# A change to a kernel

A Trainium2 kernel in Tile. Each change is traced through the code before it is run; then its result is given, and at the end why.

## The inputs

The reference program's inputs, by name, type and shape:

~~~text
L0_attn_x: float32 [1, 2048, 256]
L0_attn_W_qkv: float32 [256, 768]
L0_attn_W_o: float32 [256, 256]
L0_ffn_w_gate_up: float32 [2048, 256]
L0_ffn_w_proj: float32 [256, 1024]
L1_attn_Wq: float32 [256, 256]
L1_attn_bq: float32 [256]
L1_attn_Wk: float32 [256, 256]
L1_attn_bk: float32 [256]
L1_attn_Wv: float32 [256, 256]
L1_attn_bv: float32 [256]
L1_attn_Wo: float32 [256, 256]
L1_attn_bo: float32 [256]
L1_ffn_w_gate: float32 [256, 1024]
L1_ffn_w_up: float32 [256, 1024]
L1_ffn_w_down: float32 [1024, 256]
~~~

## The kernel

This version passes the check below. Parts that the changes do not touch are left out, as marked.

~~~python
from collections import deque
from contextlib import ExitStack
import ml_dtypes
import numpy as np
import concourse.bass as bass
import concourse.tile as tile
from concourse import mybir
from concourse._compat import with_exitstack
from concourse.masks import make_identity
F32 = mybir.dt.float32
BF16 = mybir.dt.bfloat16
AF = mybir.ActivationFunctionType
ALU = mybir.AluOpType
AX = mybir.AxisListType
PSUM = bass.MemoryType.PSUM
P = 128
S = 2048
E = 256
DC = E // P
H = 16
D = E // H
SLOT = 32
G = 4
F = 1024
FC = F // P
CH = 512
NCH = S // CH
T = CH // P
ORDER = (1, 2, 3, 0)
HALF = 64
MASK = -1.0e30
RB = D
RM = D + 1
@with_exitstack
def macaron_kernel(ctx: ExitStack, tc: tile.TileContext, a, out):
    nc = tc.nc
    cpool = ctx.enter_context(tc.tile_pool(name="const", bufs=1))
    wpool = ctx.enter_context(tc.tile_pool(name="weights", bufs=1))
    xpool = ctx.enter_context(tc.tile_pool(name="x", bufs=1))
    ps2 = ctx.enter_context(tc.tile_pool(name="ps2", bufs=2, space=PSUM))
    ps3 = ctx.enter_context(tc.tile_pool(name="ps3", bufs=3, space=PSUM))
    ps1 = ctx.enter_context(tc.tile_pool(name="ps1", bufs=1, space=PSUM))
    def ps_pair(name):
        return ps2.tile([P, 2, CH], F32, tag="pair", name=name)
    def ps_one(name):
        return ps3.tile([P, CH], F32, tag="one", name=name)
    def ps_acc(name):
        return ps1.tile([P, CH], F32, tag="acc", name=name)
# ... lines 49 to 58 left out
    xs = [xpool.tile([P, DC, CH], F32, tag=f"x{c}", name=f"x{c}") for c in range(NCH)]
    xns = [xpool.tile([P, DC, CH], F32, tag=f"xn{c}", name=f"xn{c}") for c in range(NCH)]
    def load_x(c, engine):
        engine.dma_start(
            out=xs[c], in_=a["xT"][:, c * CH : (c + 1) * CH].rearrange("(dc p) s -> p dc s", p=P)
        )
    ident = cpool.tile([P, P], F32, name="ident")
    make_identity(nc, ident)
    mask_w = cpool.tile([P, CH], BF16, name="mask_w")
# ... lines 68 to 72 left out
    half_m = cpool.tile([P, P], BF16, name="half_m")
# ... lines 74 to 76 left out
    mean_m = cpool.tile([P, P], F32, name="mean_m")
    nc.vector.memset(mean_m, 1.0 / E)
    ones_m = cpool.tile([P, P], F32, name="ones_m")
    nc.vector.memset(ones_m, 1.0)
    eps_ln = cpool.tile([P, 1], F32, name="eps_ln")
    nc.vector.memset(eps_ln, 1e-5)
    eps_rms = cpool.tile([P, 1], F32, name="eps_rms")
    nc.vector.memset(eps_rms, 4 * float(np.finfo(np.float32).eps))
    lpool = ctx.enter_context(tc.tile_pool(name="ln", bufs=1))
    ffn0_scope = ExitStack()
    w0pool = ffn0_scope.enter_context(tc.tile_pool(name="weights0", bufs=1, side="right"))
    wgu0 = w0pool.tile([P, DC, 2 * F], F32, name="wgu0")
    wp0 = w0pool.tile([P, FC, E], F32, name="wp0")
    slope4 = w0pool.tile([P, H], F32, name="slope4")
    base4 = w0pool.tile([P, NCH, H], F32, name="base4")
    alibi = w0pool.tile([P, H, T * NCH], F32, name="alibi")
    jcol = w0pool.tile([P, S // P], F32, name="jcol")
    block_of = w0pool.tile([P, P], BF16, name="block_of")
    later_block = w0pool.tile([P, P], BF16, name="later_block")
    raw_scope = ExitStack()
    rp = raw_scope.enter_context(tc.tile_pool(name="quant_raw", bufs=6))
    qp = raw_scope.enter_context(tc.tile_pool(name="quant", bufs=3))
    def quantize(i):
        if i < 4 * DC:
            n, dc = (0, 2, 1, 3)[i // DC], i % DC
            raw = rp.tile([P, 512], F32, tag="raw", name=f"raw{i}")
            nc.sync.dma_start(
                out=raw, in_=a["w_gu0"][dc * P : (dc + 1) * P, n * 512 : (n + 1) * 512]
            )
            dst = wgu0[:, dc, n * 512 : (n + 1) * 512]
        else:
            n = i - 4 * DC
            raw = rp.tile([P, 2, E], F32, tag="raw", name=f"raw{i}")
            nc.sync.dma_start(
                out=raw,
                in_=a["w_p0"][n * 2 * P : (n + 1) * 2 * P, :].rearrange("(fc p) d -> p fc d", p=P),
            )
            raw = raw.rearrange("p f d -> p (f d)")
            dst = wp0[:, 2 * n : 2 * n + 2, :].rearrange("p f d -> p (f d)")
        wb = qp.tile([P, 512], BF16, tag="wb", name=f"wb{i}")
        nc.vector.tensor_copy(wb, raw)
        aw = qp.tile([P, 512], BF16, tag="aw", name=f"aw{i}")
        nc.scalar.activation(aw, wb, AF.Abs)
        sg = qp.tile([P, 512], BF16, tag="sg", name=f"sg{i}")
        nc.scalar.activation(sg, wb, AF.Sign)
        yield
        ps = ps_one(f"psq{i}")
        nc.tensor.matmul(ps, lhsT=half_m, rhs=aw, start=True, stop=True)
        yield
        sc = qp.tile([P, 512], BF16, tag="sc", name=f"sc{i}")
        nc.vector.tensor_scalar(sc, ps, 1.0 / 64.0, 1e-8, ALU.mult, ALU.max)
        big = qp.tile([P, 512], BF16, tag="big", name=f"big{i}")
        nc.vector.scalar_tensor_tensor(big, sc, 257.0 / 512.0, aw, ALU.mult, ALU.is_lt)
        q = qp.tile([P, 512], BF16, tag="q", name=f"q{i}")
        nc.vector.tensor_tensor(q, big, sg, ALU.mult)
        wh = qp.tile([P, 512], BF16, tag="wh", name=f"wh{i}")
        nc.vector.tensor_tensor(wh, q, sc, ALU.mult)
        df = qp.tile([P, 512], BF16, tag="df", name=f"df{i}")
        nc.vector.tensor_tensor(df, wh, wb, ALU.subtract)
        wq = qp.tile([P, 512], BF16, tag="wq", name=f"wq{i}")
        nc.gpsimd.tensor_tensor(wq, wb, df, ALU.add)
        nc.scalar.copy(dst, wq)
        yield
    def load_attn(layer):
        wqkv = wpool.tile([P, DC, 3 * E], F32, tag="wqkv", name=f"wqkv{layer}")
        nc.sync.dma_start(out=wqkv, in_=a[f"w_qkv{layer}"].rearrange("(dc p) f -> p dc f", p=P))
        wo = wpool.tile([P, G // 2, E], F32, tag="wo", name=f"wo{layer}")
        nc.sync.dma_start(out=wo, in_=a[f"w_o{layer}"].rearrange("(q p) d -> p q d", p=P))
        return wqkv, wo
    background = deque()
    held = deque()
    pending = [0] * NCH
    def draw(work):
        while work and next(work[0], "end") == "end":
            work.popleft()
    def pull():
        draw(background)
    def ready(c):
        while pending[c]:
            pull()
    def root(ps, eps, scale, name):
        tt = lpool.tile([P, CH // SLOT, SLOT], F32, tag="tt", name=f"tt_{name}")
        nc.vector.transpose(tt.rearrange("p b s -> p (b s)"), ps)
        r = lpool.tile([P, CH // SLOT], F32, tag="r", bufs=2, name=f"r_{name}")
        nc.scalar.activation(r, tt[:, :, 0], AF.Sqrt, bias=eps, scale=scale)
        return r
    def spread(r, name):
        nc.vector.reciprocal(r, r)
        sd = lpool.tile([P, CH], F32, tag="sd", bufs=2, name=f"sd_{name}")
        nc.vector.transpose(
            sd.rearrange("p (b s) -> p b s", s=SLOT),
            r.unsqueeze(2).to_broadcast([P, CH // SLOT, SLOT]),
        )
        return sd
    def layernorm(c, name):
        pending[c] += 1
        def pieces():
            x, xn = xs[c], xns[c]
            s = lpool.tile([P, CH], F32, tag="s", bufs=2, name=f"s_{name}")
            nc.gpsimd.tensor_tensor(s, x[:, 0, :], x[:, 1, :], ALU.add)
            yield
            pm = ps_one(f"pm_{name}")
            nc.tensor.matmul(pm, lhsT=mean_m, rhs=s, start=True, stop=True)
            xc = lpool.tile([P, DC, CH], F32, tag="xc", name=f"xc_{name}")
            nc.vector.tensor_tensor(
                xc, x, pm.unsqueeze(1).to_broadcast([P, DC, CH]), ALU.subtract
            )
            nc.scalar.activation(xn, xc, AF.Square)
            v = lpool.tile([P, CH], F32, tag="s", bufs=2, name=f"v_{name}")
            nc.gpsimd.tensor_tensor(v, xn[:, 0, :], xn[:, 1, :], ALU.add)
            yield
            pv = ps_one(f"pv_{name}")
            nc.tensor.matmul(pv, lhsT=mean_m, rhs=v, start=True, stop=True)
            r = root(pv, eps_ln, 1.0, f"ln_{name}")
            yield
            sd = spread(r, f"ln_{name}")
            for dc in range(DC):
                nc.gpsimd.tensor_tensor(xn[:, dc, :], xc[:, dc, :], sd, ALU.mult)
            pending[c] -= 1
            yield
        return pieces()
    def gate_up(xn, wgu, f, name):
        pg = ps_pair(f"pg_{name}")
        for half in range(2):
            for dc in range(DC):
                nc.tensor.matmul(
                    pg[:, half, :],
                    lhsT=wgu[:, dc, half * F + f * P : half * F + (f + 1) * P],
                    rhs=xn[:, dc, :],
                    start=dc == 0,
                    stop=dc == DC - 1,
                )
        return pg
    def down(po, h, w, dc, fs):
        for f in fs:
            nc.tensor.matmul(
                po,
                lhsT=w[:, f, dc * P : (dc + 1) * P],
                rhs=h[:, f, :],
                start=f == 0,
                stop=f == FC - 1,
            )
    def member(xn, wgu, f, to, hp, name):
        pg = gate_up(xn, wgu, f, f"{name}_{f}")
        sl = hp.tile([P, CH], F32, tag="sl", bufs=2, name=f"sl_{name}_{f}")
        nc.scalar.activation(sl, pg[:, 0, :], AF.Silu)
        nc.vector.tensor_tensor(to, sl, pg[:, 1, :], ALU.mult)
    def steps0(c, h, hp, name):
        ss = hp.tile([P, CH], F32, tag="ss", bufs=2, name=f"ss_{name}")
        for f in range(FC):
            member(xns[c], wgu0, f, h[:, f, :], hp, name)
            if f == 0:
                nc.gpsimd.tensor_tensor(ss, h[:, f, :], h[:, f, :], ALU.mult)
            else:
                sq = hp.tile([P, CH], F32, tag="sq", bufs=2, name=f"sq_{name}_{f}")
                nc.scalar.activation(sq, h[:, f, :], AF.Square)
                nc.gpsimd.tensor_tensor(ss, ss, sq, ALU.add)
            yield
        return ss
    def tail0(c, h, ss, hp, name):
        pss = ps_one(f"pss_{name}")
        nc.tensor.matmul(pss, lhsT=ones_m, rhs=ss, start=True, stop=True)
        r = root(pss, eps_rms, 4.0 / F, f"rms_{name}")
        yield
        inv = spread(r, f"rms_{name}")
        yield
        for dc in range(DC):
            po = ps_one(f"po_{name}_{dc}")
            down(po, h, wp0, dc, range(FC))
            y = hp.tile([P, CH], F32, tag="y", bufs=2, name=f"y_{name}_{dc}")
            nc.vector.tensor_tensor(y, po, inv, ALU.mult)
            nc.gpsimd.tensor_tensor(xs[c][:, dc, :], y, xs[c][:, dc, :], ALU.add)
            yield
    def steps1(c, h, hp, name, sparse):
        for q in range(FC // 4):
            hr = hp.tile([P, 4, CH], F32, tag="hr", bufs=2, name=f"hr_{name}_{q}")
            for r in range(4):
                member(xns[c], w1[0], 4 * q + r, hr[:, r, :], hp, name)
                if r == 3:
                    sparse.append(sparsify(h[:, 4 * q : 4 * q + 4, :], hr, hp, f"{name}_{q}"))
                yield
    def sparsify(h, hr, hp, name):
        ab = hp.tile([P, 4, CH], F32, tag="ab", bufs=1, name=f"ab_{name}")
        nc.scalar.activation(ab, hr, AF.Abs)
        ge = hp.tile([P, 6, CH], BF16, tag="ge", bufs=2, name=f"ge_{name}")
        at = 0
        for m in range(3):
            n = 3 - m
            nc.vector.tensor_tensor(
                ge[:, at : at + n, :],
                ab[:, m : m + 1, :].to_broadcast([P, n, CH]),
                ab[:, m + 1 : 4, :],
                ALU.is_ge,
            )
            at += n
            if m == 0:
                yield
        ct = hp.tile([P, 4, CH], BF16, tag="ct", bufs=2, name=f"ct_{name}")
        nc.gpsimd.tensor_tensor(ct[:, 0, :], ge[:, 0, :], ge[:, 1, :], ALU.add)
        nc.gpsimd.tensor_tensor(ct[:, 0, :], ct[:, 0, :], ge[:, 2, :], ALU.add)
        nc.gpsimd.tensor_tensor(ct[:, 1, :], ge[:, 0, :], ge[:, 3, :], ALU.subtract)
        nc.gpsimd.tensor_tensor(ct[:, 1, :], ct[:, 1, :], ge[:, 4, :], ALU.subtract)
        yield
        nc.vector.tensor_tensor(ct[:, 2:4, :], ge[:, 1:3, :], ge[:, 3:5, :], ALU.add)
        nc.vector.tensor_tensor(ct[:, 2, :], ct[:, 2, :], ge[:, 5, :], ALU.subtract)
        nc.vector.tensor_tensor(ct[:, 3, :], ct[:, 3, :], ge[:, 5, :], ALU.add)
        bounds = ((2.0, ALU.is_ge), (-1.0, ALU.is_le), (0.0, ALU.is_le), (1.0, ALU.is_le))
        for r in (2, 3, 0, 1):
            bound, op = bounds[r]
            nc.vector.scalar_tensor_tensor(h[:, r, :], ct[:, r, :], bound, hr[:, r, :], op, ALU.mult)
            if r == 2:
                yield
        yield
    def tail1(c, h, name, at_end):
        pos = [ps_acc(f"po_{name}_0"), ps_one(f"po_{name}_1")]
        for fs in (range(FC // 2), range(FC // 2, FC)) if at_end else (range(FC),):
            for dc in range(DC):
                down(pos[dc], h, w1[1], dc, fs)
                if fs[-1] == FC - 1:
                    nc.vector.scalar_tensor_tensor(
                        xs[c][:, dc, :], pos[dc], 0.5, xs[c][:, dc, :], ALU.mult, ALU.add
                    )
                yield
    def feed_forwards(stages):
        with tc.tile_pool(name=f"ffn_{stages[0][1]}", bufs=1) as hp:
            tail = None
            sparse = deque()
            for s, (kind, stage, order) in enumerate(stages):
                for c in order:
                    ready(c)
                    name = f"{stage}_{c}"
                    h = hp.tile([P, FC, CH], F32, tag="h", bufs=2, name=f"h_{name}")
                    if kind == 0:
                        work = steps0(c, h, hp, name)
                    else:
                        work = steps1(c, h, hp, name, sparse)
                    for f in range(FC):
                        next(work)
                        draw(sparse)
                        if tail and f in tail[0]:
                            next(tail[1])
                            if f == tail[0][-1]:
                                tail[2]()
                                tail = None
                        quantize_on()
                        pull()
                    def done(c=c, s=s):
                        if s == len(stages) - 1:
                            ending(c, stages[s][1])
                        else:
                            background.append(layernorm(c, f"{stages[s + 1][1]}_{c}"))
                    if kind == 0:
                        try:
                            next(work)
                        except StopIteration as end:
                            tail = ((0, 1, 2, 4), tail0(c, h, end.value, hp, name), done)
                    else:
                        last = s == len(stages) - 1 and c == order[-1]
                        tail = ((4, 5), tail1(c, h, name, last), done)
            for k, _ in enumerate(tail[1]):
                while k == 1 and sparse:
                    draw(sparse)
            tail[2]()
    def attention(layer, following):
        wqkv, wo = attn_w[layer]
        VW = D + 1
        with ExitStack() as st:
            kv = st.enter_context(tc.tile_pool(name=f"kv{layer}", bufs=1))
            ap = st.enter_context(tc.tile_pool(name=f"at{layer}", bufs=2))
            kT = [
                kv.tile([P, G, CH], F32, tag=f"kT{c}", name=f"kT{layer}_{c}") for c in range(NCH)
            ]
            va = [
                kv.tile([P, T, H * VW + SLOT - VW], F32, tag=f"va{c}", name=f"va{layer}_{c}")
                for c in range(NCH)
            ]
            qtok = [kv.tile([P, H, SLOT], F32, tag=f"qt{i}", name=f"qt{layer}_{i}") for i in range(2)]
            ktok = [kv.tile([P, H, SLOT], F32, tag=f"kt{i}", name=f"kt{layer}_{i}") for i in range(2)]
            more_q = [
                kv.tile([P, T, 4, SLOT], F32, tag=f"mq{i}", name=f"mq{layer}_{i}") for i in range(2)
# ... lines 357 to 369 left out
            nc.gpsimd.memset(va[3], 1.0)
            acc = ps_acc(f"pav{layer}")
            qTs = {}
            qMs = {}
            zts = {}
            zs = {}
            def project(c, t, lo, hi):
                pp = ps_one(f"pp{layer}_{c}_{t}_{lo}")[:, 0 : hi - lo]
                for dc in range(DC):
                    nc.tensor.matmul(
                        pp,
                        lhsT=xns[c][:, dc, t * P : (t + 1) * P],
                        rhs=wqkv[:, dc, lo:hi],
                        start=dc == 0,
                        stop=dc == DC - 1,
                    )
                return pp
            def rotate(pp, lo, tt, to, name):
                raw = ap.tile([P, H, D], F32, tag="rr", bufs=2, name=f"rr{name}")
                nc.vector.tensor_tensor(
                    raw,
                    pp.rearrange("p (h d) -> p h d", d=D),
                    b_qkv[:, lo : lo + E].rearrange("p (h d) -> p h d", d=D),
                    ALU.add,
                )
                turned = ap.tile([P, H, D], F32, tag="rs", bufs=1, name=f"rs{name}")
                for o in range(2):
                    nc.gpsimd.tensor_tensor(
                        turned[:, :, o::2],
                        raw[:, :, 1 - o :: 2],
                        sin_t[:, tt, o::2].unsqueeze(1).to_broadcast([P, H, D // 2]),
                        ALU.mult,
                    )
                nc.vector.tensor_tensor(
                    raw, raw, cos_t[:, tt, :].unsqueeze(1).to_broadcast([P, H, D]), ALU.mult
                )
                nc.gpsimd.tensor_tensor(to, raw, turned, ALU.add)
            def turn(tok, to, name):
                pt = ps_one(f"pt{name}").rearrange("p (g s) -> p g s", g=G)
                for g in range(G):
                    nc.tensor.transpose(
                        pt[:, g, :],
                        tok[:, 4 * g : 4 * g + 4, :].rearrange("p h s -> p (h s)"),
                        ident,
                    )
                nc.scalar.copy(to, pt)
            def prep_kv(c):
                ready(c)
                for t in range(T):
# ... lines 419 to 423 left out
                    if layer == 0:
                        nc.gpsimd.tensor_copy(
                            kt[:, :, RB], jcol[:, tt : tt + 1].to_broadcast([P, H])
                        )
                        nc.scalar.copy(
                            kt[:, :, 0:D], pp[:, 0:E].rearrange("p (h d) -> p h d", d=D)
                        )
                        nc.scalar.copy(vs, pv)
                    else:
                        rotate(pp[:, 0:E], E, tt, kt[:, :, 0:D], f"k{tt}")
                        nc.vector.tensor_tensor(
                            vs,
                            pv,
                            b_qkv[:, 2 * E :].rearrange("p (h d) -> p h d", d=D),
                            ALU.add,
                        )
                    yield
                    if t > 0:
                        turn(ktok[(tt - 1) % 2], kT[c][:, :, (t - 1) * P : t * P], f"k{layer}_{tt - 1}")
                        yield
                turn(kt, kT[c][:, :, (T - 1) * P :], f"k{layer}_{tt}")
                done.add(("kv", c))
                yield
            def prep_q(c):
                ready(c)
                qT = ap.tile([P, G, CH], F32, tag="qT", bufs=2, name=f"qT{layer}_{c}")
                qTs[c] = qT
                for t in range(T):
# ... lines 452 to 454 left out
                    if layer == 0:
                        nc.scalar.copy(qt[:, :, 0:D], pp.rearrange("p (h d) -> p h d", d=D))
                    else:
                        rotate(pp, 0, tt, qt[:, :, 0:D], f"q{tt}")
# ... lines 459 to 466 left out
            def mx_unit(n, t, kc, slots):
                c, g = divmod(n, G)
                if n not in mxs:
                    mxs[n] = ap.tile([P, T, 4, NCH], F32, tag="mx", name=f"mx{layer}_{n}")
                mx = mxs[n]
                w = (t + 1) * P if kc == c else CH
                for hh in slots:
# ... lines 474 to 486 left out
                    else:
                        junk = ap.tile(
# ... lines 489 to 500 left out
            def mx_end(n, k):
# ... lines 502 to 504 left out
                neg = ap.tile([P, T, 4], F32, tag="neg", name=f"neg{layer}_{n}")
# ... lines 506 to 524 left out
            def mx_turn(n, k):
                c, g = divmod(n, G)
                pt = ps_one(f"ptm{layer}_{n}")
                for t in range(T):
                    nc.tensor.transpose(
                        pt[:, t * P : (t + 1) * P],
                        more_q[k % 2][:, t, :, :].rearrange("p h s -> p (h s)"),
                        ident,
                    )
                qM = ap.tile([P, CH], F32, tag="qM", bufs=2, name=f"qM{layer}_{n}")
                nc.vector.tensor_tensor(qM, pt, qTs[c][:, g, :], ALU.add)
                qMs[n] = qM
            def st_pair(n, kb, hp):
                c, g = divmod(n, G)
                kc, t = divmod(kb, T)
# ... lines 540 to 552 left out
            def exp_pair(n, kb, hp, ps):
# ... lines 554 to 567 left out
                pT = ap.tile([P, 2, CH], F32, tag="pT", bufs=5, name=f"pT{layer}_{n}_{kb}_{hp}")
# ... lines 569 to 591 left out
                return pT
            def av_part(n, kb, pTs, part):
                c, g = divmod(n, G)
                kc, t = divmod(kb, T)
# ... lines 596 to 611 left out
            def divide(n, t):
                c, g = divmod(n, G)
                q, r = divmod(g, 2)
                if (c, q) not in zts:
                    zts[c, q] = ap.tile(
                        [P, CH // SLOT, SLOT], F32, tag="zt", name=f"zt{layer}_{c}_{q}"
                    )
                yt = ap.tile([P, P // SLOT, SLOT], F32, tag="yt", bufs=3, name=f"yt{layer}_{n}_{t}")
# ... lines 620 to 622 left out
                rd = ap.tile([P, P // SLOT], F32, tag="rd", bufs=3, name=f"rd{layer}_{n}_{t}")
# ... lines 624 to 630 left out
            def turn_back(c, q):
                if q == 0:
                    zs[c] = ap.tile([P, G // 2, CH], F32, tag="z", bufs=1, name=f"z{layer}_{c}")
                nc.vector.transpose(zs[c][:, q, :], zts.pop((c, q)).rearrange("p b s -> p (b s)"))
# ... lines 635 to 657 left out
            for n in groups:
                first.append(len(slots))
                slots += [(n, kb) for kb in range((n // G + 1) * T)]
            LEAD = 3
            maxima = {}
            def put(slot, k, t, kc):
                maxima.setdefault(max(slot, -1), []).append((groups[k], k, t, kc))
            c0 = ORDER[0]
            for kc in range(c0):
                for t in range(T):
                    put(-1, 0, t, kc)
            for t in range(T):
                put(-1, 0, t, c0)
            for k in range(1, len(groups)):
                c = groups[k] // G
                at0, width = first[k - 1] - LEAD, first[k] - first[k - 1]
                for j, t in enumerate((2, 1, 0)):
                    put(at0 + j, k, t, c)
                full = [(t, kc) for kc in range(c) for t in range(T)]
                for j, (t, kc) in enumerate(full):
                    put(at0 + LEAD + j * (width - T) // len(full), k, t, kc)
                put(at0 + width - 1, k, 3, c)
            later = []
            now = [0]
            def at(steps, fn, *args):
                later.append((now[0] + steps, fn, args))
            def run_due(all_of=False):
                while True:
                    due = [x for x in later if all_of or x[0] <= now[0]]
                    if not due:
                        return
                    later.remove(due[0])
                    due[0][1](*due[0][2])
            done = set()
            preps = deque()
            def step():
                draw(preps)
            def need(*what):
                while what not in done:
                    assert preps, what
                    step()
# ... lines 699 to 702 left out
            def mx_next(unit, heads):
                n, k, t, kc = unit
                need("q", n // G)
                need("kv", kc)
                mx_unit(n, t, kc, heads)
                if 3 in heads:
                    left[n] -= 1
                    if not left[n]:
                        mx_end(n, k)
                        at(1, mx_turn, n, k)
            preps.extend((prep_kv(0), prep_q(c0)))
            need("q", c0)
            preps.extend(prep_kv(c) for c in range(1, c0 + 1))
            for unit in maxima[-1]:
                step()
                step()
                mx_next(unit, (0, 1, 2, 3))
                pull()
                now[0] += 1
                run_due()
            last = None
            def turned(n):
                if n % 2 == 1:
                    c, q = divmod(n // 2, G // 2)
                    at(2, turn_back, c, q)
                    if q == G // 2 - 1:
                        for dc in range(DC):
                            at(3 + dc, output, c, dc)
            for i, (n, kb) in enumerate(slots):
                c = n // G
                if kb == 0 and n % G == 0:
                    j = ORDER.index(c) + 1
                    if j < NCH:
                        if ORDER[j] > c:
                            preps.append(prep_kv(ORDER[j]))
                        preps.append(prep_q(ORDER[j]))
                if n not in qMs:
                    run_due(all_of=True)
                units = maxima.get(i, [])
                pTs = [None, None]
                ps = st_pair(n, kb, 1)
                if units:
                    mx_next(units[0], (0, 1))
                pTs[1] = exp_pair(n, kb, 1, ps)
                if last:
                    av_part(*last, 0)
                ps = st_pair(n, kb, 0)
                if units:
                    mx_next(units[0], (2, 3))
                pTs[0] = exp_pair(n, kb, 0, ps)
                if last:
                    av_part(*last, 1)
# ... lines 755 to 758 left out
                run_due()
                if preps and (c == c0 or i % 2):
                    step()
                else:
                    pull()
                last = (n, kb, pTs)
                now[0] += 1
# ... lines 766 to 768 left out
            run_due(all_of=True)
            background.extend(held)
            held.clear()
    def ending(c, stage):
        if stage == "f3":
            nc.sync.dma_start(
                out=out[:, c * CH : (c + 1) * CH].rearrange("(dc p) s -> p dc s", p=P), in_=xs[c]
            )
        else:
            background.append(layernorm(c, f"after_{stage}_{c}"))
    def quantizer():
        tiles = [quantize(i) for i in range(6 * DC)]
        next(tiles[0])
        next(tiles[1])
        next(tiles[0])
        for i, q in enumerate(tiles):
            next(q)
            if i + 1 < len(tiles):
                next(tiles[i + 1])
            if i + 2 < len(tiles):
                next(tiles[i + 2])
            yield
    quants = quantizer()
    def quantize_on():
        next(quants, None)
    load_x(0, nc.scalar)
    begin = layernorm(0, "f0_0")
    for k in range(4):
        next(begin)
        next(quants)
    for c in range(1, NCH):
        load_x(c, nc.scalar)
        background.append(layernorm(c, f"f0_{c}"))
    for t, k in (
        (slope4, "slope4"), (base4, "base4"), (alibi, "alibi"), (jcol, "jcol"),
        (block_of, "block_of"), (later_block, "later_block"),
    ):
        nc.gpsimd.dma_start(out=t, in_=a[k])
    attn_w = {0: load_attn(0)}
    w1 = None
    feed_forwards([(0, "f0", range(NCH))])
    raw_scope.close()
    attention(0, "f1")
    attn_w[1] = load_attn(1)
    w1pool = ctx.enter_context(tc.tile_pool(name="weights1", bufs=1))
    wgu1 = w1pool.tile([P, DC, 2 * F], F32, name="wgu1")
    nc.sync.dma_start(out=wgu1, in_=a["w_gu1"].rearrange("(dc p) f -> p dc f", p=P))
    wd1 = w1pool.tile([P, FC, E], F32, name="wd1")
    nc.sync.dma_start(out=wd1, in_=a["w_d1"].rearrange("(fc p) d -> p fc d", p=P))
    w1 = (wgu1, wd1)
    cos_t = w1pool.tile([P, S // P, D], F32, name="cos_t")
    sin_t = w1pool.tile([P, S // P, D], F32, name="sin_t")
    b_qkv = w1pool.tile([P, 3 * E], F32, name="b_qkv")
    b_o = w1pool.tile([P, DC], F32, name="b_o")
    for t, k in ((cos_t, "cos"), (sin_t, "sin"), (b_qkv, "b_qkv1"), (b_o, "b_o1")):
        nc.sync.dma_start(out=t, in_=a[k])
    feed_forwards([(0, "f1", ORDER), (1, "f2", (ORDER[0], ORDER[-1], *ORDER[1:-1]))])
    ffn0_scope.close()
    attention(1, "f3")
    feed_forwards([(1, "f3", ORDER)])
def _constants():
    f32 = np.float32
    slopes = (2.0 ** (-8.0 / np.arange(1, H + 1))).astype(f32)
    base = (np.arange(NCH) * CH + CH // 2).astype(f32)
    p = np.arange(P)[:, None, None]
    off = np.arange(T * NCH)[None, None, :]
    rel = (p + P * (off - (NCH - 1) * T) - CH // 2).astype(f32)
    theta = np.power(10000.0, -(np.arange(0, D, 2) / D)).astype(f32).repeat(2)
    angles = np.arange(S, dtype=f32)[:, None] * theta[None, :]
    sign = np.tile(np.array([-1.0, 1.0], f32), D // 2)
    b = np.arange(P)[:, None] % SLOT
    block = np.arange(P)[None, :] // SLOT
    block_of = (b == block).astype(ml_dtypes.bfloat16)
    later_block = np.where((b > block) & (b < P // SLOT), f32(MASK), f32(0))
    def by_tile(v):
        return np.ascontiguousarray(v.reshape(S // P, P, D).transpose(1, 0, 2))
    return {
        "block_of": block_of,
        "later_block": later_block.astype(ml_dtypes.bfloat16),
        "slope4": np.tile(4 * slopes, (P, 1)),
        "base4": np.tile((4 * slopes)[None, :] * base[:, None], (P, 1, 1)),
        "alibi": np.ascontiguousarray(slopes[None, :, None] * rel),
        "jcol": np.ascontiguousarray(np.arange(S, dtype=f32).reshape(S // P, P).T),
        "cos": by_tile(np.cos(angles)),
        "sin": by_tile(np.sin(angles) * sign),
    }
def _pairs(w):
    return w.reshape(G // 2, 2, 4, D, -1).transpose(0, 2, 1, 3, 4).reshape(H * D, -1)
def kernel(**inputs):
    import concourse.bacc as _bacc
# ... lines 859 to 862 left out
    def grouped(w):
        return w.reshape(FC // 4, P, 4, -1).transpose(0, 2, 1, 3).reshape(F, -1)
    arrays = {
        "xT": v["L0_attn_x"][0].T,
# ... lines 867 to 877 left out
        "b_qkv1": np.tile(
            np.concatenate([v["L1_attn_bq"], v["L1_attn_bk"], v["L1_attn_bv"]]), (P, 1)
        ),
        "w_o1": _pairs(v["L1_attn_Wo"].T),
        "b_o1": v["L1_attn_bo"].reshape(DC, P).T,
    }
    arrays.update(_constants())
    arrays = {f"in_{k}": np.ascontiguousarray(x) for k, x in arrays.items()}
    nc = _bacc.Bacc("TRN2", target_bir_lowering=False, num_devices=1)
    args = {
        k[3:]: nc.dram_tensor(k, x.shape, _mybir.dt.from_np(x.dtype), kind="ExternalInput").ap()
        for k, x in arrays.items()
    }
    out = nc.dram_tensor("out_dram", (E, S), F32, kind="ExternalOutput").ap()
    with _tile.TileContext(nc) as tc:
        macaron_kernel(tc, args, out)
    r = _run(nc, [arrays], core_ids=[0])
    return np.ascontiguousarray(r.results[0]["out_dram"].T)[None]
~~~

## The check

Each version is built for the chip and then run in the instruction-level simulator with its race detector on. The run must end, and the outputs must be finite and agree with the reference within bounds. A version can fail by a data race, a semaphore race, a deadlock, NaN or inf, wrong values, a read of memory that it has not written, or a refusal by the build. The simulator fills memory that was never written with NaN and refuses most reads of bytes that still belong to an earlier tile. Tile gives a tile its slot at its first write; tiles of one tag take their slots in the order in which the code first writes them, while other ready work may be reordered; a deadlock over slots is found when the kernel is built. The race detector takes semaphore waits and drains, with what follows from them, as order. Queue order serves between TensorE's matmuls and transposes, except in the row-tile case below; on another engine it does not order a compute instruction's write after an earlier compute instruction's read, whatever the distance. It also counts as data races, when nothing orders them, two engines on one PSUM bank and 32-partition quadrant, reads included; two matmuls from different row tiles of one tiling mode into one bank and quadrant; and two Pool instructions in which different Q7 cores both read or both write the same 16 partitions, the cores being counted from each operand's start partition. A wait on an engine's compute instruction covers its earlier compute instructions. Most reads of SBUF or PSUM bytes last written under another tensor's name are refused, padding included.

## Change 1, to the kernel above

~~~diff
--- before.py
+++ after.py
@@ -85,8 +85,8 @@
     lpool = ctx.enter_context(tc.tile_pool(name="ln", bufs=1))
     ffn0_scope = ExitStack()
     w0pool = ffn0_scope.enter_context(tc.tile_pool(name="weights0", bufs=1, side="right"))
-    wgu0 = w0pool.tile([P, DC, 2 * F], F32, name="wgu0")
-    wp0 = w0pool.tile([P, FC, E], F32, name="wp0")
+    wgu0 = w0pool.tile([P, DC, 2 * F], BF16, name="wgu0")
+    wp0 = w0pool.tile([P, FC, E], BF16, name="wp0")
     slope4 = w0pool.tile([P, H], F32, name="slope4")
     base4 = w0pool.tile([P, NCH, H], F32, name="base4")
     alibi = w0pool.tile([P, H, T * NCH], F32, name="alibi")
@@ -113,29 +113,25 @@
             )
             raw = raw.rearrange("p f d -> p (f d)")
             dst = wp0[:, 2 * n : 2 * n + 2, :].rearrange("p f d -> p (f d)")
-        wb = qp.tile([P, 512], BF16, tag="wb", name=f"wb{i}")
-        nc.vector.tensor_copy(wb, raw)
-        aw = qp.tile([P, 512], BF16, tag="aw", name=f"aw{i}")
-        nc.scalar.activation(aw, wb, AF.Abs)
-        sg = qp.tile([P, 512], BF16, tag="sg", name=f"sg{i}")
-        nc.scalar.activation(sg, wb, AF.Sign)
+        aw = qp.tile([P, 512], BF16, tag="aw", bufs=4, name=f"aw{i}")
+        nc.scalar.activation(aw, raw, AF.Abs)
+        sg = qp.tile([P, 512], BF16, tag="sg", bufs=4, name=f"sg{i}")
+        nc.scalar.activation(sg, raw, AF.Sign)
         yield
-        ps = ps_one(f"psq{i}")
+        ps = ps_acc(f"psq{i}")
         nc.tensor.matmul(ps, lhsT=half_m, rhs=aw, start=True, stop=True)
         yield
         sc = qp.tile([P, 512], BF16, tag="sc", name=f"sc{i}")
         nc.vector.tensor_scalar(sc, ps, 1.0 / 64.0, 1e-8, ALU.mult, ALU.max)
         big = qp.tile([P, 512], BF16, tag="big", name=f"big{i}")
         nc.vector.scalar_tensor_tensor(big, sc, 257.0 / 512.0, aw, ALU.mult, ALU.is_lt)
+        df = qp.tile([P, 512], BF16, tag="df", name=f"df{i}")
+        nc.vector.tensor_tensor(df, sc, aw, ALU.subtract)
         q = qp.tile([P, 512], BF16, tag="q", name=f"q{i}")
         nc.vector.tensor_tensor(q, big, sg, ALU.mult)
         wh = qp.tile([P, 512], BF16, tag="wh", name=f"wh{i}")
-        nc.vector.tensor_tensor(wh, q, sc, ALU.mult)
-        df = qp.tile([P, 512], BF16, tag="df", name=f"df{i}")
-        nc.vector.tensor_tensor(df, wh, wb, ALU.subtract)
-        wq = qp.tile([P, 512], BF16, tag="wq", name=f"wq{i}")
-        nc.gpsimd.tensor_tensor(wq, wb, df, ALU.add)
-        nc.scalar.copy(dst, wq)
+        nc.vector.tensor_tensor(wh, aw, df, ALU.add)
+        nc.vector.tensor_tensor(dst, wh, q, ALU.mult)
         yield
     def load_attn(layer):
         wqkv = wpool.tile([P, DC, 3 * E], F32, tag="wqkv", name=f"wqkv{layer}")
@@ -150,24 +146,42 @@
         while work and next(work[0], "end") == "end":
             work.popleft()
     def pull():
-        draw(background)
+        for work in list(background)[:2]:
+            if next(work, "end") == "end":
+                background.remove(work)
     def ready(c):
         while pending[c]:
             pull()
     def root(ps, eps, scale, name):
         tt = lpool.tile([P, CH // SLOT, SLOT], F32, tag="tt", name=f"tt_{name}")
         nc.vector.transpose(tt.rearrange("p b s -> p (b s)"), ps)
-        r = lpool.tile([P, CH // SLOT], F32, tag="r", bufs=2, name=f"r_{name}")
+        r = lpool.tile([P, CH // SLOT], F32, tag="r", bufs=3, name=f"r_{name}")
         nc.scalar.activation(r, tt[:, :, 0], AF.Sqrt, bias=eps, scale=scale)
         return r
-    def spread(r, name):
+    def spread(r, pool, bufs, name):
         nc.vector.reciprocal(r, r)
-        sd = lpool.tile([P, CH], F32, tag="sd", bufs=2, name=f"sd_{name}")
+        sd = pool.tile([P, CH], F32, tag="sd", bufs=bufs, name=f"sd_{name}")
         nc.vector.transpose(
             sd.rearrange("p (b s) -> p b s", s=SLOT),
             r.unsqueeze(2).to_broadcast([P, CH // SLOT, SLOT]),
         )
         return sd
+    def high(t):
+        t = t.bitcast(BF16)
+        return t.rearrange(
+            "p a (n two) -> p a n two" if len(t.shape) == 3 else "p (n two) -> p n two", two=2
+        )[..., 1]
+    def low(t):
+        t = t.bitcast(BF16)
+        return t.rearrange(
+            "p a (n two) -> p a n two" if len(t.shape) == 3 else "p (n two) -> p n two", two=2
+        )[..., 0]
+    def split(c, hp, name):
+        xn = xns[c]
+        mid = hp.tile([P, DC, CH], F32, tag="xmid", bufs=2, name=f"xm_{name}")
+        nc.vector.tensor_tensor(mid, xn, high(xn), ALU.subtract)
+        nc.vector.tensor_tensor(low(xn), mid, high(mid), ALU.subtract)
+        return high(xn), high(mid), low(xn)
     def layernorm(c, name):
         pending[c] += 1
         def pieces():
@@ -175,9 +189,10 @@
             s = lpool.tile([P, CH], F32, tag="s", bufs=2, name=f"s_{name}")
             nc.gpsimd.tensor_tensor(s, x[:, 0, :], x[:, 1, :], ALU.add)
             yield
+            yield
             pm = ps_one(f"pm_{name}")
             nc.tensor.matmul(pm, lhsT=mean_m, rhs=s, start=True, stop=True)
-            xc = lpool.tile([P, DC, CH], F32, tag="xc", name=f"xc_{name}")
+            xc = lpool.tile([P, DC, CH], F32, tag="xc", bufs=2, name=f"xc_{name}")
             nc.vector.tensor_tensor(
                 xc, x, pm.unsqueeze(1).to_broadcast([P, DC, CH]), ALU.subtract
             )
@@ -185,11 +200,12 @@
             v = lpool.tile([P, CH], F32, tag="s", bufs=2, name=f"v_{name}")
             nc.gpsimd.tensor_tensor(v, xn[:, 0, :], xn[:, 1, :], ALU.add)
             yield
+            yield
             pv = ps_one(f"pv_{name}")
             nc.tensor.matmul(pv, lhsT=mean_m, rhs=v, start=True, stop=True)
             r = root(pv, eps_ln, 1.0, f"ln_{name}")
             yield
-            sd = spread(r, f"ln_{name}")
+            sd = spread(r, lpool, 2, f"ln_{name}")
             for dc in range(DC):
                 nc.gpsimd.tensor_tensor(xn[:, dc, :], xc[:, dc, :], sd, ALU.mult)
             pending[c] -= 1
@@ -216,49 +232,81 @@
                 start=f == 0,
                 stop=f == FC - 1,
             )
-    def member(xn, wgu, f, to, hp, name):
-        pg = gate_up(xn, wgu, f, f"{name}_{f}")
-        sl = hp.tile([P, CH], F32, tag="sl", bufs=2, name=f"sl_{name}_{f}")
+    def gate_up0(xp, f, name):
+        pg = ps_pair(f"pg_{name}")
+        for half in range(2):
+            for part in range(3):
+                for dc in range(DC):
+                    nc.tensor.matmul(
+                        pg[:, half, :],
+                        lhsT=wgu0[:, dc, half * F + f * P : half * F + (f + 1) * P],
+                        rhs=xp[part][:, dc, :],
+                        start=part == 0 and dc == 0,
+                        stop=part == 2 and dc == DC - 1,
+                    )
+        return pg
+    def member(pg, to, hp, name):
+        sl = hp.tile([P, CH], F32, tag="sl", bufs=2, name=f"sl_{name}")
         nc.scalar.activation(sl, pg[:, 0, :], AF.Silu)
         nc.vector.tensor_tensor(to, sl, pg[:, 1, :], ALU.mult)
-    def steps0(c, h, hp, name):
+    def steps0(c, xp, h, hp, name):
         ss = hp.tile([P, CH], F32, tag="ss", bufs=2, name=f"ss_{name}")
+        mids = [hp.tile([P, 4, CH], F32, tag="hr", bufs=4, name=f"hm_{name}_{q}") for q in range(2)]
+        def last_part(f):
+            m = mids[f // 4][:, f % 4, :]
+            nc.vector.tensor_tensor(low(h[:, f, :]), m, high(m), ALU.subtract)
         for f in range(FC):
-            member(xns[c], wgu0, f, h[:, f, :], hp, name)
+            member(gate_up0(xp, f, f"{name}_{f}"), h[:, f, :], hp, f"{name}_{f}")
+            m = mids[f // 4][:, f % 4, :]
+            nc.vector.tensor_tensor(m, h[:, f, :], high(h[:, f, :]), ALU.subtract)
             if f == 0:
                 nc.gpsimd.tensor_tensor(ss, h[:, f, :], h[:, f, :], ALU.mult)
             else:
                 sq = hp.tile([P, CH], F32, tag="sq", bufs=2, name=f"sq_{name}_{f}")
                 nc.scalar.activation(sq, h[:, f, :], AF.Square)
                 nc.gpsimd.tensor_tensor(ss, ss, sq, ALU.add)
+                last_part(f - 1)
             yield
-        return ss
-    def tail0(c, h, ss, hp, name):
+        last_part(FC - 1)
+        parts = [
+            (high(h[:, f, :]), high(mids[f // 4][:, f % 4, :]), low(h[:, f, :])) for f in range(FC)
+        ]
+        return ss, parts
+    def tail0(c, ss, parts, hp, name):
+        yield
         pss = ps_one(f"pss_{name}")
         nc.tensor.matmul(pss, lhsT=ones_m, rhs=ss, start=True, stop=True)
         r = root(pss, eps_rms, 4.0 / F, f"rms_{name}")
         yield
-        inv = spread(r, f"rms_{name}")
-        yield
+        inv = spread(r, hp, 1, f"rms_{name}")
         for dc in range(DC):
             po = ps_one(f"po_{name}_{dc}")
-            down(po, h, wp0, dc, range(FC))
-            y = hp.tile([P, CH], F32, tag="y", bufs=2, name=f"y_{name}_{dc}")
+            for f in range(FC):
+                for part in range(3):
+                    nc.tensor.matmul(
+                        po,
+                        lhsT=wp0[:, f, dc * P : (dc + 1) * P],
+                        rhs=parts[f][part],
+                        start=f == 0 and part == 0,
+                        stop=f == FC - 1 and part == 2,
+                    )
+            y = hp.tile([P, CH], F32, tag="y", bufs=1, name=f"y_{name}_{dc}")
             nc.vector.tensor_tensor(y, po, inv, ALU.mult)
             nc.gpsimd.tensor_tensor(xs[c][:, dc, :], y, xs[c][:, dc, :], ALU.add)
             yield
     def steps1(c, h, hp, name, sparse):
         for q in range(FC // 4):
-            hr = hp.tile([P, 4, CH], F32, tag="hr", bufs=2, name=f"hr_{name}_{q}")
+            hr = hp.tile([P, 4, CH], F32, tag="hr", bufs=4, name=f"hr_{name}_{q}")
             for r in range(4):
-                member(xns[c], w1[0], 4 * q + r, hr[:, r, :], hp, name)
+                f = 4 * q + r
+                member(gate_up(xns[c], w1[0], f, f"{name}_{f}"), hr[:, r, :], hp, f"{name}_{f}")
                 if r == 3:
                     sparse.append(sparsify(h[:, 4 * q : 4 * q + 4, :], hr, hp, f"{name}_{q}"))
                 yield
     def sparsify(h, hr, hp, name):
-        ab = hp.tile([P, 4, CH], F32, tag="ab", bufs=1, name=f"ab_{name}")
+        ab = h
         nc.scalar.activation(ab, hr, AF.Abs)
-        ge = hp.tile([P, 6, CH], BF16, tag="ge", bufs=2, name=f"ge_{name}")
+        ge = hp.tile([P, 6, CH], BF16, tag="ge", bufs=1, name=f"ge_{name}")
         at = 0
         for m in range(3):
             n = 3 - m
@@ -301,25 +349,32 @@
         with tc.tile_pool(name=f"ffn_{stages[0][1]}", bufs=1) as hp:
             tail = None
             sparse = deque()
+            xp = None
             for s, (kind, stage, order) in enumerate(stages):
-                for c in order:
+                for at, c in enumerate(order):
                     ready(c)
                     name = f"{stage}_{c}"
                     h = hp.tile([P, FC, CH], F32, tag="h", bufs=2, name=f"h_{name}")
                     if kind == 0:
-                        work = steps0(c, h, hp, name)
+                        work = steps0(c, xp or split(c, hp, name), h, hp, name)
+                        xp = None
                     else:
                         work = steps1(c, h, hp, name, sparse)
                     for f in range(FC):
                         next(work)
-                        draw(sparse)
+                        quantize_on()
+                        pull()
                         if tail and f in tail[0]:
                             next(tail[1])
                             if f == tail[0][-1]:
                                 tail[2]()
                                 tail = None
+                        draw(sparse)
                         quantize_on()
-                        pull()
+                        if kind == 0 and f >= FC - 2 and not xp and at + 1 < NCH:
+                            b = order[at + 1]
+                            if not pending[b]:
+                                xp = split(b, hp, f"{stage}_{b}")
                     def done(c=c, s=s):
                         if s == len(stages) - 1:
                             ending(c, stages[s][1])
@@ -329,7 +384,7 @@
                         try:
                             next(work)
                         except StopIteration as end:
-                            tail = ((0, 1, 2, 4), tail0(c, h, end.value, hp, name), done)
+                            tail = ((0, 1, 2, 3), tail0(c, *end.value, hp, name), done)
                     else:
                         last = s == len(stages) - 1 and c == order[-1]
                         tail = ((4, 5), tail1(c, h, name, last), done)
@@ -778,24 +833,25 @@
             background.append(layernorm(c, f"after_{stage}_{c}"))
     def quantizer():
         tiles = [quantize(i) for i in range(6 * DC)]
-        next(tiles[0])
-        next(tiles[1])
-        next(tiles[0])
+        for i in range(3):
+            next(tiles[i])
         for i, q in enumerate(tiles):
             next(q)
-            if i + 1 < len(tiles):
-                next(tiles[i + 1])
-            if i + 2 < len(tiles):
-                next(tiles[i + 2])
+            if i + 3 < len(tiles):
+                next(tiles[i + 3])
+            yield
+            next(q)
             yield
     quants = quantizer()
     def quantize_on():
         next(quants, None)
     load_x(0, nc.scalar)
     begin = layernorm(0, "f0_0")
-    for k in range(4):
+    for k in range(6):
         next(begin)
-        next(quants)
+        if k in (0, 2, 4, 5):
+            next(quants)
+            next(quants)
     for c in range(1, NCH):
         load_x(c, nc.scalar)
         background.append(layernorm(c, f"f0_{c}"))
@@ -822,7 +878,7 @@
     b_o = w1pool.tile([P, DC], F32, name="b_o")
     for t, k in ((cos_t, "cos"), (sin_t, "sin"), (b_qkv, "b_qkv1"), (b_o, "b_o1")):
         nc.sync.dma_start(out=t, in_=a[k])
-    feed_forwards([(0, "f1", ORDER), (1, "f2", (ORDER[0], ORDER[-1], *ORDER[1:-1]))])
+    feed_forwards([(0, "f1", ORDER), (1, "f2", (1, 2, 0, 3))])
     ffn0_scope.close()
     attention(1, "f3")
     feed_forwards([(1, "f3", ORDER)])
~~~

### Trace

1. Inventory, in diff order.
 - `wgu0`, `wp0` become BF16.
 - `quantize` loses `wb` and `wq`, uses four buffers for `aw`/`sg`, moves its PSUM tile to tag `acc`, and writes `dst` from VectorE.
 - `pull` advances two background generators. `r` gets 3 buffers, and `spread` takes a pool.
 - New helpers are `high`, `low` and `split`, with tag `xmid`.
 - `layernorm` gains two yields and `xc` gets 2 buffers.
 - `gate_up0` and `tail0` run three bf16 parts, and `steps0` uses `mids` of tag `hr` (4 buffers).
 - `sparsify` sets `ab = h`, and `ge` and `y` drop to 1 buffer.
 - The `feed_forwards` order inside a step changes, with early `split`; tail steps are 0..3.
 - The quantizer pacing, the prelude and the f2 order change.

2. Quantized values. The old result was wb + (q·sc − wb), with q = big·sign. For q = ±1, that is sign·(aw + (sc − aw)); for q = 0 it is 0. The new lines give `df = sc - aw`, `wh = aw + df`, `dst = wh * q`. Rounding to bf16 is symmetric in sign, so each value agrees. Abs of `raw` rounded on output equals Abs of the rounded value. All results were already bf16 before the old copy to F32, so BF16 storage loses nothing.

3. Does every weight exist before its first read? Tile follows code order, so the yields need counting. The first `next(quants)` runs stage one of tiles 0, 1, 2, the matmul of 0 and stage one of 3; the second finishes tile 0. Tile i is finished by yield 2i+2. The prelude gives four times two, 8 yields: tiles 0..3, i.e. n=0 and n=2 for both dc, which is gate and up for f=0..3. Each f then calls `quantize_on()` twice, so before f=4 the count is 16: tiles 4..7, n=1 and n=3. After f=7 it is 24: tiles 8..11, all of `wp0`. Its first reader, `tail0`, runs in the next chunk. Every read follows its write.

4. Slots in the quantizer. `aw{i+3}` is written before tile i's final stage, so i..i+3 are live: four tiles, `bufs=4`. `psq{i}` is read by `sc` before `psq{i+1}` is written, so one `acc` bank suffices. Kind 0 does not use `acc` otherwise.

5. Prelude layernorm. `pieces` now has six yields, and `range(6)` reaches the last, after `pending[c] -= 1`. Chunk 0 is ready.

6. Two layernorms at once: can tag `s` (2 buffers) block? Each generator holds one live tile of it. In lockstep: s_A, s_B, then pm_A reads s_A before v_A is written, then likewise B. With lag 2: s_A, v_A, s_B, pv_A, v_B; v_A's reader precedes v_B. `xc` lives from piece 3 to 6, two at most. `r` can have two of these plus the rms one, three. `tt` is read at once. `background.remove(work)` is safe because the loop runs over a copied list. No slot waits on later code.

7. The split. `high` takes the odd 16-bit half of a little-endian F32, a truncated bf16. `mid = xn - high(xn)` is exact with at most 16 significant bits; `high(mid)` takes 8, and the remainder fits bf16 and is written to `low(xn)`, which is not an input of that instruction. The three parts sum to xn. The same holds for h: `mids` is written from full h, `ss`/`sq` read full h, and only at f+1 does `last_part(f)` overwrite the low half; Tile orders that write after the GpSimd and ScalarE reads. f=7 is closed by the `last_part(FC - 1)` after the loop. Is xns[c] read as F32 later? The next reader follows a new layernorm that rewrites it.

8. Matmuls. Both operands are bf16, with a moving step of two elements. The Trainium skill's SBUF page asks for a start on a multiple of the element size; offset 2 bytes is fine. `start` is true once per bank: half 0 and half 1 are separate 2 KiB banks, so neither clears the other's bits. `down`'s replacement starts only at f=0, part 0, and stops at the last.

9. Early split. It runs at f=6 or 7 if `not pending[b]`. Both stages' layernorms have been created by then: f0's before `feed_forwards`, f1's before it through `background.extend(held)` (the output code is partly left out). `xmid` holds the current and the next chunk: 2 buffers. At the last chunk `at + 1 < NCH` is false, so `xp` stays None for f2.

10. Tail. `tail0` yields four times: empty, root, dc=0, dc=1, matching (0, 1, 2, 3); `done` comes after dc=1. `*end.value` unpacks (ss, parts) into the right places. `mids` of chunk c live to f=3 of c+1, whose own two make four `hr` slots; c+2 reuses them after release. In f2's first chunk, hr q=0 and q=1 take the two others.

11. Order (1, 2, 0, 3) for f2. Could `ready(0)` pass before layernorm f2_0 exists? f1_0's tail finishes at f=3 of the first f2 chunk, and chunk 0 is third. f2_1 and f2_2 are created while f1 chunks 2 and 3 run, and f2_3 during f1 chunk 0. `ready` then drains each.

12. `ab = h`. Abs writes h[4q..4q+3]; all six comparisons read it before the first `scalar_tensor_tensor` writes h, which reads `ct` and `hr` only. The h slot's previous tile ended with a tail in the chunk before, at f=4,5 if it was kind 1 and at f=0..3 if kind 0, ahead of the Abs at f=3. q=0 runs over f=3..6, q=1 over f=7,0,1,2, so `ge` with one buffer is free, and `tail1` at f=4 sees all of h. At the end, `k == 1` drains q=1 before the second halves.

13. Space in the f1/f2 phase, bytes: const (printed tiles) 2880, weights 8192, x 32768, ln 18624, weights0 14208, weights1 29728. The ffn pool: h 32768, xmid 8192, sl 4096, ss 4096, sq 4096, hr 32768, sd 2048, y 2048, ge 6144, ct 8192, total 104448. Sum 210848 against about 212,800 (about 208 KiB): it fits by about 2,000. Lines 49 to 58 are left out and could add tiles.

14. Attention 1 gains 4160 bytes in `ln`. Outside it 92192 are used, leaving about 120,600. Printed tiles of attention come to about 117900; `junk` and the output tiles are not shown. This total cannot be formed. The f0 phase is about 202600, clear.

15. Weighing. No fault follows from the printed lines. The residual risk is space in the f1/f2 phase and in attention 1. The riskiest new access is the in-place write of `low(h[:, f, :])`, closed by its place after the `sq`/`ss` reads with Tile ordering it. The forecast is that the version passes.

Verdict before the run: it passes the check (chance of passing: 83 in 100).

### Result

The version passed the check. It also gave the right result on a Trainium2 chip.

## Why change 1 passed

A near version deadlocked:

~~~text
DeadlockException: Deadlock detected!
Tile wqkv1_9630 (needed by I-9631, InstDMACopy from kernel.py::138) is waiting for a slot of tag 'wqkv' of pool 'weights' (bufs=1); all of that tag's slots are held by wqkv0_251.
Tile wo1_9632 (needed by I-9633, InstDMACopy from kernel.py::140) is waiting for a slot of tag 'wo' of pool 'weights' (bufs=1); all of that tag's slots are held by wo0_253.
Tile xc_f0_2_376 (needed by I-377, InstTensorTensor from kernel.py::196) is waiting for a slot of tag 'xc' of pool 'ln' (bufs=1); all of that tag's slots are held by xc_f0_1_369.
[cut]
~~~

From that version to this one (the hunks that bear on the fault; 9 others are left out):

~~~diff
--- before.py
+++ after.py
@@ -193,5 +193,5 @@
             pm = ps_one(f"pm_{name}")
             nc.tensor.matmul(pm, lhsT=mean_m, rhs=s, start=True, stop=True)
-            xc = lpool.tile([P, DC, CH], F32, tag="xc", name=f"xc_{name}")
+            xc = lpool.tile([P, DC, CH], F32, tag="xc", bufs=2, name=f"xc_{name}")
             nc.vector.tensor_tensor(
                 xc, x, pm.unsqueeze(1).to_broadcast([P, DC, CH]), ALU.subtract
~~~

The tightest place is the pair of layernorms that `for work in list(background)[:2]` advances together. For `f0_1` and `f0_2` each writes `xc` in the third piece and reads it last in the sixth, `xn[:, dc, :], xc[:, dc, :], sd`. So `xc` of `f0_2` is first written, in code order, three pulls before the last read of `xc` of `f0_1`. Two tiles are live, and `tag="xc", bufs=2` gives each a slot.

The near version had the same tag without `bufs=2`, in a pool of `bufs=1`. Its message says that xc_f0_2_376, which I-377 needs, waits for a slot while xc_f0_1_369 holds the only one. That is the wait which the second buffer removes. The `wqkv` and `wo` entries are likely downstream: layer 1's weights wait for layer 0's, whose attention comes after the blocked chunks.

The message is cut, so the rest of the cycle is not shown. One slot alone need not close a cycle, and 9 other hunks, not printed, also differ between the two versions. `xc` with two buffers and nothing else changed is not run. The rule on slots comes from the check's text and the message.

The trace in hindsight. The forecast was right. Step 6 decided it: it found "two at most" for `xc`, in lockstep and at a lag of two, and the near run supports that count. Recounted: tile i ends at yield 2i+2; printed tiles give 210848 bytes in the f1/f2 phase, about 2,000 below about 212,800; attention's printed tiles give 117984 against about 120,600. The build settles the space doubts of steps 13 and 14, which rested partly on left-out lines; step 9 rested partly on the unseen filling of `held`. Step 6 did not say what a single `xc` buffer would do.

To carry over. When a change advances two generators in turn that share pool tags, count per tag the tiles between first write and last read in the new code order, and compare with that tag's `bufs`.
